# A change to a kernel

A Trainium2 kernel in raw Bass. Each change is traced through the code before it is run; then its result is given, and at the end why.

## The inputs

The reference program's inputs, by name, type and shape:

~~~text
x: float32 [4, 512, 128]
ctx_1024: float32 [4, 77, 128]
L0_xattn_Wq: float32 [128, 128]
L0_xattn_bq: float32 [128]
L0_xattn_Wk: float32 [128, 128]
L0_xattn_bk: float32 [128]
L0_xattn_Wv: float32 [128, 128]
L0_xattn_bv: float32 [128]
L0_xattn_Wo: float32 [128, 128]
L0_xattn_bo: float32 [128]
L0_ffn_w_router: float32 [8, 128]
L0_ffn_Wg: float32 [8, 256, 128]
L0_ffn_Wu: float32 [8, 256, 128]
L0_ffn_Wd: float32 [8, 128, 256]
L0_ffn_sg: float32 [256, 128]
L0_ffn_su: float32 [256, 128]
L0_ffn_sd: float32 [128, 256]
L1_attn_W_qkv: float32 [384, 128]
L1_xattn_ln_media_w: float32 [128]
L1_xattn_ln_media_b: float32 [128]
L1_xattn_ln_lat_w: float32 [128]
L1_xattn_ln_lat_b: float32 [128]
L1_xattn_Wq: float32 [128, 1024]
L1_xattn_bq: float32 [1024]
L1_xattn_Wkv: float32 [128, 2048]
L1_xattn_bkv: float32 [2048]
L1_xattn_Wout: float32 [1024, 128]
L1_xattn_bout: float32 [128]
L1_ffn_cn_w1: float32 [128, 128]
L1_ffn_cn_b1: float32 [128]
L1_ffn_cn_w2: float32 [128, 64]
L1_ffn_cn_b2: float32 [64]
L1_ffn_cn_w3: float32 [64, 32]
L1_ffn_cn_b3: float32 [32]
L1_ffn_cn_w4: float32 [32, 1]
L1_ffn_cn_b4: float32 [1]
L1_ffn_gc_w1: float32 [128, 64]
L1_ffn_gc_b1: float32 [64]
L1_ffn_gc_w2: float32 [64, 32]
L1_ffn_gc_b2: float32 [32]
L1_ffn_gc_w3: float32 [32, 1]
L1_ffn_gc_b3: float32 [1]
L1_ffn_adaptive_range: float32 [1]
~~~

## The kernel

This version passes the check below. Parts that the changes do not touch are left out, as marked.

~~~python
from contextlib import ExitStack
import concourse.bass as bass
from concourse import mybir
F32 = mybir.dt.float32
F32R = mybir.dt.float32r
U32 = mybir.dt.uint32
ACT = mybir.ActivationFunctionType
ALU = mybir.AluOpType
AX = mybir.AxisListType
P = 128
B, S, D = 4, 512, 128
NT = S // P
TILES = B * NT
CK = 77
NH = 16
DH = D // NH
DW = 64
INNER = NH * DW
NHP = NH // 2
PAIRS = B * NHP
KEYS = S + CK
KEYS_PAD = KEYS + 1
KB = (KEYS + P - 1) // P
E, HID = 8, 256
# ... lines 25 to 38 left out
LN_KEYS = ([("A", b) for b in range(B)] + [("media", 0)] + [("B", b) for b in range(B)]
           + [("C", b) for b in range(B)] + D_NORMS
           + [("E", b) for b in range(B)] + [("F", b) for b in range(B)])
LN = {key: n for n, key in enumerate(LN_KEYS)}
# ... lines 43 to 50 left out
        at = CK * h
# ... lines 52 to 89 left out
        for kind, b in between0(tt):
# ... lines 91 to 111 left out
        for kind, b in between0(tt):
# ... lines 113 to 128 left out
LA, LV = lane_a_tasks(), lane_v_tasks()
SLOTS = 2 * KB
STEPS = PAIRS
MAX_UNITS = {0: [0], 1: [1, 2], 2: [3, 4], 3: [5, 6], 4: [7], 5: [8, 9]}
OD_STEPS = {(0, 8): (1, 0), (0, 9): (1, 1), (2, 9): (2, 0), (3, 9): (2, 1), (5, 9): (3, 0), (6, 9): (3, 1)}
LAT_STEPS = {1: 1, 4: 2, 7: 3}
NORM_STEPS = {(p, slot): (i, b) for p, b in LAT_STEPS.items() for i, slot in enumerate((1, 3, 4, 6))}
def step_tasks(p):
    t = {}
    if p + 2 < PAIRS:
        t[0], t[3], t[5] = [("Q", p + 2)], [("K", p + 2)], [("Kt", p + 2)]
    if p + 1 < PAIRS:
        t[6] = [("c", p + 1)]
    b, hp = divmod(p, NHP)
    if b + 1 < B and hp >= NHP - KB:
        j = hp - (NHP - KB)
        t[2] = [("V", b + 1, 2 * j)]
        t[7] = [("V", b + 1, 2 * j + 1)]
    if b == 0 and hp < NHP - KB:
        for slot, j in ((2, 2 * hp), (7, 2 * hp + 1)):
            if j < KB:
                t[slot] = [("V", 0, 2 * j + 1)]
    if p:
        t[8] = [("oT", p - 1)]
    if b and hp == 0:
        t[9] = [("yE", b - 1)]
    for slot in range(8, SLOTS):
        if (p, slot) in OD_STEPS:
            t.setdefault(slot, []).append(("oD",) + OD_STEPS[p, slot])
    if p in LAT_STEPS:
        t.setdefault(9, []).append(("latT", LAT_STEPS[p]))
    return t
def splits(tasks, slot):
    now = [(key, 0) for key in tasks.get(slot, []) if key[0] in ("Q", "K", "Kt")]
    return ([(key, 1) for key in tasks.get(slot - 1, []) if key[0] in ("Q", "K")] + now
            + [(key, 1) for key, _ in now if key[0] == "Kt"])
PROLOGUE = ([("Q", 0), ("K", 0), ("Kt", 0), ("soft",), ("V", 0, 0), ("max", 0), ("max", 1), ("V", 0, 2), ("max", 2), ("max", 3),
             ("V", 0, 4), ("max", 4), ("max", 5), ("V", 0, 6), ("max", 6), ("max", 7), ("V", 0, 8), ("max", 8), ("max", 9),
             ("qT", 2), ("c", 0), ("kv", 2), ("Q", 1), ("qT", 3), ("K", 1), ("kv", 3), ("Kt", 1)])
EPILOGUE = [("oT", PAIRS - 1), ("yE", B - 1)]
def proj_tasks():
    t = [key for key in PROLOGUE if key[0] not in ("max", "soft", "qT")]
    for p in range(STEPS):
        for slot in range(SLOTS):
            t += step_tasks(p).get(slot, [])
    return {key: n for n, key in enumerate(t + EPILOGUE)}
PJ = proj_tasks()
def decoder(nc, x, ctx, wq0, bq0, wk0, bk0, wv0, bv0, wo0, bo0, w_router, w_g, w_u, w_d, s_g, s_u, s_d, w_qkv,
# ... lines 177 to 179 left out
    with es:
        def sb(name, shape, dt=F32):
            return es.enter_context(nc.sbuf_tensor(name, shape, dt))
        def sem(name):
            return es.enter_context(nc.semaphore(name))
# ... lines 185 to 187 left out
        XS = {"0": X_EVEN, "A": X_ODD, "B": X_EVEN, "C": X_ODD, "D": X_EVEN, "E": X_ODD}
        xt_at = nc.sbuf_base
        XT = sb("XT", [P, B, S])
# ... lines 191 to 198 left out
        MEDT = sb("MEDT", [P, B, KEYS_PAD - S])
        st = sb("st", [P, 2, NT, 6])
        mv = sb("mv", [P, len(LN), NT, 2])
        ve = sb("ve", [P, len(LN), NT])
        rs = sb("rs", [P, len(LN), NT])
# ... lines 204 to 210 left out
        iota = sb("iota", [P, E])
# ... lines 212 to 217 left out
        wrT = sb("wrT", [P, E])
        lnw = sb("lnw", [P, 4])
        wout1s = sb("wout1s", [P, INNER // P, D])
        b1s = sb("b1s", [P, 3, INNER // P])
# ... lines 222 to 236 left out
        lg = sb("lg", [P, B, NT, E])
        top = sb("top", [P, B, NT, E])
        topi = sb("topi", [P, B, NT, E], U32)
# ... lines 240 to 243 left out
        eq = sb("eq", [P, 2, NT, E])
        comb = sb("comb", [P, B, NT, E])
# ... lines 246 to 253 left out
        QA = [[sb(f"QA{r}{h}", [P, S], F32R) for h in range(2)] for r in range(3)]
        KA = [[sb(f"KA{r}{h}", [P, KEYS_PAD], F32R) for h in range(2)] for r in range(3)]
        QB = [[sb(f"QB{r}{h}", [P, S], F32R) for h in range(2)] for r in range(3)]
        KBt = [[sb(f"KB{r}{h}", [P, KEYS_PAD], F32R) for h in range(2)] for r in range(3)]
# ... lines 258 to 263 left out
        VXA = sb("VXA", [P, 2, KB, NH, DW + 1])
        NW = HB * EXPERTS * D
        vflat = VXA[:].rearrange("p a j h d -> p (a j h d)")
# ... lines 267 to 272 left out
        XHI = over("XHI", reg_at + 4 * (6400 - 2 * S), [P, 2, S])
        XLO = over("XLO", xt_at, [P, B, S])
        WQHI, WQLO = over("WQHI", big_at + 4 * 5184, [P, INNER]), over("WQLO", wq1_at, [P, INNER])
        MEDHI, MEDLO = over("MEDHI", big_at + 4 * 6208, [P, B, KEYS_PAD - S]), over("MEDLO", medt_at, [P, B, KEYS_PAD - S])
        WKVHI, WKVLO = over("WKVHI", big_at + 4 * 3072, [P, 2 * INNER]), over("WKVLO", reg_at + 4 * (6400 - 2 * INNER), [P, 2 * INNER])
        LATHI, LATLO = over("LATHI", x_odd_at, [P, B, S]), over("LATLO", xt_at, [P, B, S])
# ... lines 279 to 289 left out
        bv1b = BIG[:, 5120:5120 + NHP * P].rearrange("p (c n) -> p c n", c=NHP)
# ... lines 291 to 304 left out
        OT = REG[:, 0:NHP * S].rearrange("p (c n) -> p c n", c=NHP)
# ... lines 306 to 312 left out
        PS = es.enter_context(nc.psum_tensor("PS", [P, 8, 512], F32))
        def bank_a(n):
            return PS[:, 4 + n % 2, :]
        def bank_v(n):
            return PS[:, 6 + n % 2, :]
        x_in = [sem(f"x_in{b}") for b in range(B)]
        ctx_in, w0_in, moe_in, qkv_in, perc_in, cn_in, wkv_in = (sem(n) for n in ("ctx_in", "w0_in", "moe_in", "qkv_in", "perc_in", "cn_in", "wkv_in"))
        consts = sem("consts")
        a_full, a_free, v_full, v_free = (sem(n) for n in ("a_full", "a_free", "v_full", "v_free"))
        var_ready, rstd_ready, x_ready = sem("var_ready"), sem("rstd_ready"), sem("x_ready")
        dve_seq, act_seq = sem("dve_seq"), sem("act_seq")
        sq_ready, ss_ready, rn_ready, diag_ready = (sem(n) for n in ("sq_ready", "ss_ready", "rn_ready", "diag_ready"))
        dots_ready, sim_ready, exp_ready = sem("dots_ready"), sem("sim_ready"), sem("exp_ready")
        xr_ready = sem("xr_ready")
        wide_hi, wide_lo, lathi_ready, latlo_ready, med_ready = (sem(n) for n in ("wide_hi", "wide_lo", "lathi_ready", "latlo_ready", "med_ready"))
        uphi_ready, uplo_ready, xhi_ready, xlo_ready = (sem(n) for n in ("uphi_ready", "uplo_ready", "xhi_ready", "xlo_ready"))
        vbd_in, bv1_ready, setup_done = (sem(n) for n in ("vbd_in", "bv1_ready", "setup_done"))
        s0_ready, s0_sub, p0_ready = (sem(n) for n in ("s0_ready", "s0_sub", "p0_ready"))
        dl_ready, etop_ready = sem("dl_ready"), sem("etop_ready")
# ... lines 332 to 338 stand in the diff
        gs_ready, coef_ready, state_ready, out_sem = (sem(n) for n in ("gs_ready", "coef_ready", "state_ready", "out_sem"))
        block = es.enter_context(nc.Block())
        N_W0, N_MOE, N_QKV, N_PERC, N_CN = 16 * 8, 16 * 6, 16 * 2, 16 * 10, 16 * 15
        WIDE = ([(wq1s[:, 512 * n:512 * n + 512], WQHI[:, 512 * n:512 * n + 512], WQLO[:, 512 * n:512 * n + 512]) for n in range(2)]
                + [(MEDT[:], MEDHI[:], MEDLO[:])]
                + [(wkv1s[:, 512 * n:512 * n + 512], WKVHI[:, 512 * n:512 * n + 512], WKVLO[:, 512 * n:512 * n + 512]) for n in range(4)])
        N_CONST = 20
        N_VBD = 16 * len(value_pieces())
        N_POOL = 23
        N_E_OPERANDS = 20
        def xtile(k, b):
            return XS[k][:, NT * b:NT * b + NT, :]
        @block.sync
        def _(sp):
            for b in range(B):
                sp.dma_start(XS["0"][:, NT * b:NT * b + NT, :], x[b].rearrange("(t p) d -> p t d", p=P)).then_inc(x_in[b], 16)
            sp.dma_start(ctx_sb[:], ctx.rearrange("b k d -> k b d")).then_inc(ctx_in, 16)
            for dst, src in ((wq0s, wq0), (wk0s, wk0), (wv0s, wv0), (wo0s, wo0)):
                sp.dma_start(dst[:], src).then_inc(w0_in, 16)
            for n, src in enumerate((bq0, bk0, bv0)):
                sp.dma_start(b0s[:, n:n + 1], src.rearrange("(p a) -> p a", a=1)).then_inc(w0_in, 16)
            sp.dma_start(bo0s[:], bo0.partition_broadcast(P)).then_inc(w0_in, 16)
            ne = HB * E * P
            for dst, src, shared in ((wgT, w_g, s_g), (wuT, w_u, s_u), (wdT, w_d, s_d)):
                flat = dst.rearrange("p k d -> p (k d)")
                sp.dma_start(flat[:, 0:ne], src).then_inc(moe_in, 16)
# ... lines 365 to 367 left out
            for n, src in enumerate((med_w, med_b, lat_w, lat_b)):
                sp.dma_start(lnw[:, n:n + 1], src.rearrange("(p a) -> p a", a=1)).then_inc(perc_in, 16)
            sp.dma_start(wq1s[:], wq1).then_inc(perc_in, 16)
            sp.dma_start(wout1s[:], wout1).then_inc(perc_in, 16)
            sp.dma_start(b1s[:, 0, :], bq1).then_inc(perc_in, 16)
            sp.dma_start(b1s[:, 1, :], bkv1[:, 0:NHP]).then_inc(perc_in, 16)
            sp.dma_start(b1s[:, 2, :], bkv1[:, NHP:2 * NHP]).then_inc(perc_in, 16)
            sp.dma_start(bout1s[:], bout1.partition_broadcast(P)).then_inc(perc_in, 16)
            sp.wait_ge(consts, N_CONST)
            for dst, src in ((cn1, cw1), (cn2, cw2), (cn3, cw3), (gn1, gw1), (gn2, gw2)):
                sp.dma_start(dst[0:src.shape[0], 0:src.shape[1]], src).then_inc(cn_in, 16)
            sp.dma_start(w4col[:, 0:1], cw4).then_inc(cn_in, 16)
            sp.dma_start(w4col[:, 1:2], gw3).then_inc(cn_in, 16)
            for n, src in enumerate((cb1_, cb2_, cb3_)):
                sp.dma_start(cnb[0:src.shape[0], n:n + 1], src.rearrange("(p a) -> p a", a=1)).then_inc(cn_in, 16)
            sp.dma_start(cnb[:, 3:4], cb4_.partition_broadcast(P)).then_inc(cn_in, 16)
            for n, src in enumerate((gb1, gb2)):
                sp.dma_start(gnb[0:src.shape[0], n:n + 1], src.rearrange("(p a) -> p a", a=1)).then_inc(cn_in, 16)
            sp.dma_start(gnb[:, 2:3], gb3.partition_broadcast(P)).then_inc(cn_in, 16)
            sp.dma_start(ar1[:], arange.partition_broadcast(P)).then_inc(cn_in, 16)
            sp.wait_ge(v_free, LV["v0",] + 1)
# ... lines 389 to 393 left out
            for p in range(PAIRS):
                r = p % 3
                sp.wait_ge(pj_free, PJ["c", p] + 1)
                for h in range(2):
                    row = DW * (1 - h)
                    sp.dma_start(QB[r][h][row:row + 1, :].bitcast(F32).rearrange("a (t n) -> a t n", t=NT),
                                 crow[NT * h:NT * h + NT, p % 2, :]).then_inc(c_in[r], 16)
            for b in range(B):
                sp.wait_ge(x_ready, LN["F", b] + 1)
# ... lines 403 to 405 left out
        def _(pool):
# ... lines 407 to 417 left out
            pool.iota(topi[:, 0, 0, :], pattern=[[1, E]], base=0, channel_multiplier=0).then_inc(consts, 1)
# ... lines 419 to 431 left out
            def settled(ins):
                setup[0] += 1
                ins.then_inc(setup_done, 1)
                pool.wait_ge(setup_done, setup[0])
            def last_layers():
                pool.wait_ge(cn_in, N_CN)
                settled(pool.tensor_copy(cn4[0:32, :], w4col[:, 0:1].broadcast_to([32, P])))
                settled(pool.tensor_copy(gn3[:], w4col[:, 1:2].broadcast_to([32, P])))
            def rstd(key):
                n = LN[key]
                rows = CK if key[0] == "media" else P
                pool.wait_ge(var_ready, n + 1)
                pool.tensor_tensor(rs[0:rows, n, :], ve[0:rows, n, :], half_neg[0:rows, 0:NT], ALU.pow).then_inc(rstd_ready, 1)
# ... lines 445 to 448 left out
            settled(pool.tensor_copy(bv0b[:], b0s[:, 2:3].broadcast_to([P, P])))
            for r in range(3):
                for h in range(2):
                    lo = DW * (1 - h)
                    settled(pool.memset(QB[r][h][lo:lo + DW, :].bitcast(F32), 0.0))
                    settled(pool.memset(KBt[r][h][lo:lo + DW, :].bitcast(F32), 0.0))
            for r in range(3):
                for h in range(2):
                    lo = DW * (1 - h)
                    settled(pool.memset(KBt[r][h][lo:lo + 1, :].bitcast(F32), 1.0))
            for b in range(B):
                rstd(("A", b))
            rstd(("media", 0))
            pool.wait_ge(v_free, LV["cb0",] + 1)
            def residual0(b):
                pool.wait_ge(a_full, LA["xT", "B", b] + 1)
                pool.tensor_tensor(xtile("A", b), xtile("A", b), CB0[:].unsqueeze(1).broadcast_to([P, NT, D]), ALU.add).then_inc(xr_ready, 1)
            for b in range(B - 1):
                residual0(b)
            def split_x(b):
                pool.wait_ge(xhi_ready, b + 1)
                pool.wait_ge(v_full, LV["router", b] + 1)
                pool.tensor_tensor(XLO[:, b, :], XT[:, b, :], XHI[:, b % 2, :].bitcast(F32), ALU.subtract).then_inc(xlo_ready, 1)
            def split_w(e):
                pool.wait_ge(uphi_ready, e + 1)
                blocks = slice(HB * e, HB * e + HB)
# ... lines 475 to 480 left out
            def split_lat(b):
                pool.wait_ge(lathi_ready, b + 1)
                pool.tensor_tensor(LATLO[:, b, :], LATT[:, b, :], LATHI[:, b, :].bitcast(F32), ALU.subtract).then_inc(latlo_ready, 1)
            rstd(("B", 0))
# ... lines 485 to 488 left out
            rstd(("B", 1))
# ... lines 490 to 492 left out
            rstd(("B", 2))
            rstd(("B", 3))
            def invert(b):
                pool.wait_ge(ssq_ready, b + 1)
                pool.tensor_tensor(SSQ[b], SSQ[b], half_neg[:, 0:1].broadcast_to([P, NSQ]), ALU.pow).then_inc(pow_ready, 1)
            pool.memset(VXv[:, :, :, D:D + 1], 1.0).then_inc(vx_ones, 1)
            for b in range(B):
                rstd(("C", b))
                if b < 2:
                    split_x(b + 2)
                if b < B - 1:
                    invert(b)
                if b == 0:
                    for n in range(3):
                        split_wide(n)
            split_wide(3)
            split_wide(4)
            rstd(("D", 0))
            rstd(("lat", 0))
            split_lat(0)
            split_wide(5)
# ... lines 514 to 533 stand in the diff
        @block.scalar
        def _(act):
            def evac(key, dst, rows=P, cols=512, func=ACT.Copy, shape=None, **kw):
                n = LA[key]
                act.wait_ge(a_full, n + 1)
                src = bank_a(n)[0:rows, 0:cols]
                if shape:
                    src = src.rearrange(shape[0], **shape[1])
                act.activation(dst, src, func, **kw).then_inc(a_free, 1)
            act.wait_ge(consts, N_CONST)
            for b in range(B):
                act.wait_ge(x_in[b], 16)
                for t in range(NT):
                    tt = NT * b + t
                    act.activation(BIG[:, 2048 + 128 * tt:2048 + 128 * tt + 128], XS["0"][:, tt, :], ACT.Square,
                                   accum_out=ss[:, tt:tt + 1]).then_inc(sq_ready, 1)
            for b in range(B):
                evac(("xT", "A", b), XT[:, b, :])
            for b in range(B):
# ... lines 553 to 561 left out
            def queries0(b):
                evac(("qT0", b), QT0[:, b, :], func=ACT.Identity, bias=b0s[:, 0:1])
# ... lines 564 to 575 left out
            def split_w(e):
                if e == 0:
                    act.wait_ge(moe_in, N_MOE)
                blocks = slice(HB * e, HB * e + HB)
# ... lines 580 to 582 left out
            for tt in range(TILES):
                if tt >= 2:
                    act.wait_ge(v_full, LV["pv0", tt - 2] + 1)
# ... lines 586 to 595 left out
                for kind, b in between0(tt):
                    if kind == "cT":
                        evac(("cT", b), C0T[:, b, :])
                    elif kind == "x":
                        input0(b)
                    elif kind == "q":
                        queries0(b)
                    elif kind == "media":
                        act.wait_ge(perc_in, N_PERC)
                        evac(("mediaT",), MEDT[:, :, 0:CK], cols=B * CK, shape=("p (b k) -> p b k", {"k": CK}),
                             func=ACT.Identity, scale=lnw[:, 0:1], bias=lnw[:, 1:2])
                        act.wait_ge(a_free, LA["mediaT",] + 1)
                        act.activation(MEDT[:, :, CK:CK + 1], MEDT[:, :, CK - 1:CK], ACT.Copy).then_inc(med_ready, 1)
                    elif kind == "xC":
# ... lines 610 to 630 left out
            for n in range(B * EXPERTS * HB):
# ... lines 632 to 634 left out
                act.activation(SG[:, n % 4, :], PS[:, n % 2, :], ACT.Silu).then_inc(silu_ready, 1)
# ... lines 636 to 645 left out
                if n == HB * EXPERTS + 2:
                    act.wait_ge(v_full, LV["cb1",] + 1)
# ... lines 648 to 659 left out
            def soft_ln(b):
                act.wait_ge(spe_ready, 2 * b + 2)
                act.activation(QD[:, b], QD[:, b], ACT.Ln, bias=ones[:, 0:1])
                act.activation(KD[:, b], KD[:, b], ACT.Ln, bias=ones[:, 0:1]).then_inc(sp_ready, 1)
            def latents(b):
                evac(("latT", b), LATT[:, b, :], func=ACT.Identity, scale=lnw[:, 2:3], bias=lnw[:, 3:4])
# ... lines 666 to 670 left out
                soft_ln(b)
            last = B - 1
            evac(("qT", 0), QTD[:, 0, :])
            evac(("qT", 1), QTD[:, 1, :])
            act.wait_ge(v_full, LV["down", B - 1, E] + 1)
            act.wait_ge(wkv_in, 16)
            split_wide(3)
            split_wide(4)
            evac(("xT", "D", last), XT[:, last, :])
            qkv(last)
            act.wait_ge(ssq_ready, B)
            act.activation(SSQ[last], SSQ[last], ACT.Ln, scale=LN_SCALE).then_inc(act_seq, 1)
            act.wait_ge(act_seq, 1)
            act.activation(SSQ[last], SSQ[last], ACT.Exp, scale=-0.5, bias=lnb[:]).then_inc(lnorm_ready, 1)
            split_wide(5)
            split_wide(6)
            latents(0)
            def hi(key, h):
# ... lines 689 to 706 stand in the diff
            for key in PROLOGUE:
                if key[0] in ("Q", "K", "Kt"):
                    for h in range(2):
                        hi(key, h)
                elif key[0] == "soft":
                    for b in range(2, B):
                        soft_exp(b)
                    for b in range(2, B):
                        soft_ln(b)
                elif key[0] == "qT":
                    evac(key, QTD[:, key[1], :])
            for p in range(STEPS):
                tasks = step_tasks(p)
                for slot in range(SLOTS):
                    g = SLOTS * p + slot
                    j = slot % KB
                    rows = min(P, KEYS - P * j)
                    act.wait_ge(sw_ready, g + 1)
                    if g >= 4:
                        act.wait_ge(pv_ready, g - 3)
                    act.activation(PX[0:rows, g % 4, :], PS[0:rows, g % 2, :], ACT.Exp, scale=SCALE_W).then_inc(pw_ready, 1)
                    for key, h in splits(tasks, slot):
                        hi(key, h)
                    if slot == 1 and p - 1 in LAT_STEPS:
                        lat_lead(LAT_STEPS[p - 1])
# ... lines 732 to 735 left out
            global_layers = ((gact1[:], 64, ACT.Gelu, 1.0 / S, gnb[0:64, 0:1]), (gact2[:], 32, ACT.Gelu, 1.0, gnb[0:32, 1:2]),
# ... lines 737 to 739 left out
            for c, group, layer in [(c, group, layer) for c in range(CYCLES) for group in coupling_groups(c) for layer in range(4)]:
                dst, func, scale, bias = layers[layer]
                for b in group:
# ... lines 743 to 746 left out
                    evac(("cn", c, layer, b), dst[:, b, :], func=func, scale=scale, bias=bias)
                if c == 0 and layer < 3:
                    if layer == 2:
                        act.wait_ge(coef_ready, 1)
                    gdst, rows, func, scale, bias = global_layers[layer]
                    evac(("gn", layer), gdst, rows=rows, cols=B, func=func, scale=scale, bias=bias)
        @block.vector
        def _(dve):
# ... lines 755 to 759 left out
            def norm_stats(key, src, rows=P):
                n = LN[key]
                for t in range(NT):
                    ins = dve.bn_stats(out=st[0:rows, n % 2, t, :], in_=src[0:rows, t, :])
# ... lines 764 to 768 left out
            def norm_apply(key, src, dst, rows=P):
                n = LN[key]
                dve.wait_ge(rstd_ready, n + 1)
                for t in range(NT):
                    ins = dve.tensor_scalar(dst[0:rows, t, :], src[0:rows, t, :], mv[0:rows, n, t, 0:1], rs[0:rows, n, t:t + 1],
# ... lines 774 to 779 left out
            for b in range(B):
                dve.wait_ge(sq_ready, NT * (b + 1))
                cols = slice(NT * b, NT * b + NT)
# ... lines 783 to 787 left out
            def sims(b):
                for j in range(NT):
# ... lines 790 to 794 left out
                    if b >= 2:
                        dve.wait_ge(v_full, LV["oA", b - 2] + 1)
                    dve.tensor_tensor(EX[:, b % 2, j, :], PS[:, j, :], GX[:, n % 2, :], ALU.mult).then_inc(sim_ready, 1)
            def out_a(b):
                n = LV["oA", b]
                cols = slice(NT * b, NT * b + NT)
# ... lines 801 to 806 left out
                ins.then_inc(v_free, 1)
                dve.wait_ge(v_free, n + 1)
                link(dve.tensor_tensor(Y[:, b], Y[:, b], xtile("0", b), ALU.add))
                norm_stats(("A", b), Y[:, b])
            def context0():
                n = LV["k0",]
# ... lines 813 to 817 left out
                ins.then_inc(v_free, 1)
                n = LV["v0",]
                dve.wait_ge(v_full, n + 1)
                dve.tensor_copy(v0x[:, :, :, 0:DH], bank_v(n)[0:CK, :].rearrange("p (b h d) -> p b h d", b=B, h=NH)).then_inc(v_free, 1)
                n = LV["cb0",]
                dve.wait_ge(v_full, n + 1)
                dve.tensor_tensor(CB0[:], bank_v(n)[:, 0:D], bo0s[:], ALU.add).then_inc(v_free, 1)
# ... lines 825 to 836 left out
            def max_sub(tt):
                r = tt % 2
                dve.wait_ge(s0_ready, tt + 1)
                scores = PS[:, 0:HG, 0:HPG * CK].rearrange("p a (h k) -> p a h k", k=CK)
# ... lines 841 to 846 left out
            def y_b(b):
                n = LV["yB", b]
                dve.wait_ge(v_full, n + 1)
                dve.wait_ge(xr_ready, b + 1)
                dve.tensor_tensor(Y[:, b], bank_v(n).rearrange("p (t d) -> p t d", t=NT), xtile("A", b), ALU.add).then_inc(v_free, 1)
                dve.wait_ge(v_free, n + 1)
                norm_stats(("B", b), Y[:, b])
            def divide0(tt):
                b, t = divmod(tt, NT)
                n = LV["pv0", tt]
# ... lines 857 to 859 left out
                dve.tensor_tensor(C0[:, b, t, :].rearrange("p (h d) -> p h d", h=NH), o[:, :, 0:DH],
                                  r0[:, tt % 2, :].unsqueeze(2).broadcast_to([P, NH, DH]), ALU.mult).then_inc(v_free, 1)
            def route(b):
                n = LV["router", b]
                dve.wait_ge(v_full, n + 1)
                dve.tensor_copy(lg[:, b].rearrange("p t e -> p (t e)"), bank_v(n)[:, 0:NT * E]).then_inc(v_free, 1)
                dve.wait_ge(v_free, n + 1)
# ... lines 867 to 874 left out
            def combine(b):
# ... lines 876 to 879 left out
                for i in range(2):
                    ins = dve.tensor_tensor(eq[:, i], iota[:].unsqueeze(1).broadcast_to([P, NT, E]),
                                            topf[:, b, :, i].unsqueeze(2).broadcast_to([P, NT, E]), ALU.is_equal)
                link(ins)
                for i in range(2):
                    ins = dve.tensor_tensor(eq[:, i], eq[:, i], wtop[:, b, i, :].unsqueeze(2).broadcast_to([P, NT, E]), ALU.mult)
# ... lines 886 to 888 left out
            for tt in range(TILES):
# ... lines 890 to 894 left out
                    norm_apply(("B", tt // NT - 1), Y[:, tt // NT - 1], xtile("B", tt // NT - 1))
                for kind, b in between0(tt):
                    if kind == "y":
                        y_b(b)
                    elif kind == "route":
# ... lines 900 to 904 left out
            def gate(n):
# ... lines 906 to 908 left out
                if e_all >= 3:
                    dve.wait_ge(v_full, LV["down", (e_all - 3) // EXPERTS, (e_all - 3) % EXPERTS] + 1)
                dve.tensor_tensor(HX[:, e_all % 3, k, :], PS[:, 2 + n % 2, :], SG[:, n % 4, :], ALU.mult).then_inc(h_ready, 1)
# ... lines 912 to 924 left out
            def accumulate(e_all):
                b, e = divmod(e_all, EXPERTS)
                n = LV["down", b, e]
                dve.wait_ge(v_full, n + 1)
                if e == E:
                    dve.tensor_tensor(Y[:, b], bank_v(n).rearrange("p (t d) -> p t d", t=NT), Y[:, b], ALU.add).then_inc(v_free, 1)
                else:
# ... lines 932 to 934 left out
                    ins.then_inc(v_free, 1)
                dve.wait_ge(v_free, n + 1)
                if e == E:
# ... lines 938 to 945 left out
            for e_all in range(B * EXPERTS):
# ... lines 947 to 954 left out
                if e_all == 0:
                    norm_apply(("B", B - 1), Y[:, B - 1], xtile("B", B - 1))
                    combine(B - 2)
                    dve.wait_ge(perc_in, N_PERC)
                    dve.tensor_copy(bv1b, b1s[:, 2, :].unsqueeze(2).broadcast_to([P, NHP, P])).then_inc(bv1_ready, 1)
# ... lines 960 to 962 left out
                if e_all == BIAS_ROW:
                    n = LV["cb1",]
                    dve.wait_ge(v_full, n + 1)
                    dve.tensor_tensor(CB1[:], bank_v(n)[:, 0:D], bout1s[:], ALU.add).then_inc(v_free, 1)
            def gather_kv(b, kv, freed, n):
                dve.tensor_tensor(KVB[:, b, 0:D].rearrange("p (h d) -> p h d", h=NH), kv[:, 0:D].rearrange("p (h d) -> p h d", h=NH),
                                  hmask_s[:].unsqueeze(2).broadcast_to([P, NH, DH]), ALU.mult)
                dve.tensor_scalar_add(kse[:, b:b + 1], kv[:, D:D + 1], KSUM_EPS).then_inc(freed, 1)
# ... lines 971 to 984 left out
                    norm_apply(key, Y[:, b], xtile("D", b))
                else:
                    norm_apply(key, xtile("D", b), LAT[:, b])
            def latent_norm(i, b):
# ... lines 989 to 991 left out
                elif i == 1:
                    apply_d(("D", b))
                elif i == 2:
                    dve.wait_ge(x_ready, LN["D", b] + 1)
                    norm_stats(("lat", b), xtile("D", b))
                else:
                    apply_d(("lat", b))
            for b in range(2):
                n = LV["kv", b]
                dve.wait_ge(v_full, n + 1)
                gather_kv(b, bank_v(n), v_free, n)
            for h in range(2):
                n = LV["oD", 0, h]
                dve.wait_ge(v_full, n + 1)
                quotient_d(0, h, bank_v(n)).then_inc(v_free, 1)
                dve.wait_ge(v_free, n + 1)
            latent_norm(0, 0)
            sum_squares(B - 1)
            latent_norm(1, 0)
            latent_norm(2, 0)
            scale_qk(B - 1)
            latent_norm(3, 0)
            def lo(key, h):
# ... lines 1015 to 1021 stand in the diff
                elif kind == "K":
                    lead, dst, width, bias = KA[r][h][rows, 0:S], KBt[r][h][rows, 0:S], S, b1s[rows, 1, hp:hp + 1]
                else:
                    width = KEYS_PAD - S
                    lead, dst, bias = KA[r][h][rows, S:KEYS_PAD], KBt[r][h][rows, S:KEYS_PAD], b1s[rows, 1, hp:hp + 1]
                ins = dve.scalar_tensor_tensor(dst, PS[rows, 6 + n % 2, 0:width], bias, lead.bitcast(F32), ALU.add, ALU.subtract)
                if h == 1:
                    ins.then_inc(pj_free, 1)
            def value(key):
                _, b, u = key
                n = PJ[key]
                j, half = divmod(u, 2)
                rows = min(P, KEYS - P * j)
                if b < 2 and u == 0:
                    dve.wait_ge(setup_done, N_E_OPERANDS + b)
                dve.wait_ge(pj_full, n + 1)
                dve.tensor_copy(VXA[0:rows, b % 2, j, 8 * half:8 * half + 8, 0:DW],
                                PS[0:rows, 6 + n % 2, :].rearrange("p (h d) -> p h d", h=8)).then_inc(pj_free, 1)
            def c_rows(key):
                p = key[1]
                n = PJ[key]
                dve.wait_ge(pj_full, n + 1)
                if p >= 2:
                    dve.wait_ge(c_in[(p - 2) % 3], 32 * ((p - 2) // 3 + 1))
                dve.tensor_scalar_mul(crow[:, p % 2, :], PS[0:2 * NT, 6 + n % 2, 0:P], -1.0).then_inc(pj_free, 1)
            def task(key):
                kind = key[0]
                n = PJ[key]
                if kind == "V":
                    value(key)
                elif kind == "c":
                    c_rows(key)
                elif kind == "kv":
                    dve.wait_ge(pj_full, n + 1)
                    gather_kv(key[1], PS[:, 6 + n % 2, :], pj_free, n)
                elif kind == "oD":
                    _, b, h = key
                    dve.wait_ge(pj_full, n + 1)
                    quotient_d(b, h, PS[:, 6 + n % 2, :]).then_inc(pj_free, 1)
                    dve.wait_ge(pj_free, n + 1)
                elif kind == "latT":
                    dve.wait_ge(pj_full, n + 1)
                    dve.tensor_scalar(LATT[:, key[1], :], PS[:, 6 + n % 2, :], lnw[:, 2:3], lnw[:, 3:4], ALU.mult, ALU.add).then_inc(pj_free, 1)
                elif kind == "oT":
                    dve.wait_ge(pj_full, n + 1)
                    dve.tensor_copy(OT[:, key[1] % NHP, :], PS[:, 6 + n % 2, :]).then_inc(pj_free, 1)
                else:
                    b = key[1]
                    dve.wait_ge(pj_full, n + 1)
                    dve.wait_ge(xr_ready, B + b + 1)
                    dve.tensor_tensor(Y[:, b], PS[:, 6 + n % 2, :].rearrange("p (t d) -> p t d", t=NT), xtile("D", b), ALU.add).then_inc(pj_free, 1)
            def maxima(p, u):
# ... lines 1074 to 1076 left out
                if m < NT:
                    dve.tensor_reduce(mxm[:, p % 2, h, m:m + 1], PS[:, 2 + g % 2, :], AX.X, ALU.max).then_inc(mu_free, 1)
                else:
                    dve.tensor_reduce(mxt[:, p % 2, h, :], PS[:, 2 + g % 2, 0:NT * (KEYS_PAD - S)].rearrange("p (t k) -> p t k", t=NT),
# ... lines 1081 to 1083 left out
            def head_out(head):
                p, h = divmod(head, 2)
                b = p // NHP
                o = PS[:, 4 + head % 2, 0:NT * (DW + 1)].rearrange("p (t d) -> p t d", t=NT)
                dve.wait_ge(pv_ready, KB * (head + 1))
                link(dve.reciprocal(rden[:, head % 2, :], o[:, :, DW]))
                if p >= 2:
                    dve.wait_ge(pj_full, PJ["oT", p - 2] + 1)
                dve.tensor_tensor(CT[:, p % 2, :, DW * h:DW * h + DW], o[:, :, 0:DW],
                                  rden[:, head % 2, :].unsqueeze(2).broadcast_to([P, NT, DW]), ALU.mult).then_inc(on_ready, 1)
            for key in PROLOGUE:
                if key[0] == "max":
                    maxima(0, key[1])
                elif key[0] in ("Q", "K", "Kt"):
                    for h in range(2):
                        lo(key, h)
                elif key[0] in ("soft", "qT"):
# ... lines 1101 to 1103 left out
            for p in range(STEPS):
                tasks = step_tasks(p)
                for slot in range(SLOTS):
                    if p + 1 < PAIRS:
                        for u in MAX_UNITS.get(slot, []):
                            maxima(p + 1, u)
                    if slot == 0 and p:
                        head_out(2 * p - 1)
                    if slot == KB:
                        head_out(2 * p)
                    for key, h in splits(tasks, slot - 1):
                        lo(key, h)
                    if (p, slot) in NORM_STEPS:
                        latent_norm(*NORM_STEPS[p, slot])
                    if p % NHP == 1 and p > 1:
                        b = p // NHP - 1
                        if slot == 7:
                            dve.wait_ge(pj_free, PJ["yE", b] + 1)
                            norm_stats(("E", b), Y[:, b])
                        elif slot == 8:
                            norm_apply(("E", b), Y[:, b], xtile("E", b))
                    for key in tasks.get(slot, []):
                        if key[0] not in ("Q", "K", "Kt"):
# ... lines 1127 to 1134 left out
            dve.wait_ge(pj_free, PJ["yE", B - 1] + 1)
            norm_stats(("E", B - 1), Y[:, B - 1])
            norm_apply(("E", B - 1), Y[:, B - 1], xtile("E", B - 1))
# ... lines 1138 to 1143 left out
            def back(b):
                n = LV["back", b]
                dve.wait_ge(v_full, n + 1)
                dve.tensor_tensor(Y[:, b], bank_v(n).rearrange("p (t d) -> p t d", t=NT), xtile("E", b), ALU.add).then_inc(v_free, 1)
                dve.wait_ge(v_free, n + 1)
# ... lines 1149 to 1151 left out
            for c in range(CYCLES):
                for b in range(B):
# ... lines 1154 to 1158 left out
                    n = LV["twist", c, b]
                    dve.wait_ge(v_full, n + 1)
                    dve.tensor_tensor(CP[:, b, :], CP[:, b, :], bank_v(n), ALU.mult).then_inc(v_free, 1)
                    dve.wait_ge(v_free, n + 1)
# ... lines 1163 to 1167 left out
        def _(pe):
# ... lines 1169 to 1173 left out
            def lane_v(key, emit):
                n = LV[key]
                if n >= 2:
                    pe.wait_ge(v_free, n - 1)
                emit(bank_v(n)).then_inc(v_full, 1)
            def mm(dst, lhsT, rhs, start=True, stop=True, **kw):
                return pe.matmul(dst, lhsT, rhs, start=start, stop=stop, **kw)
            def product(dst, a_hi, a_lo, b_hi, b_lo):
                mm(dst, a_hi, b_hi, stop=False)
                mm(dst, a_hi, b_lo, start=False, stop=False)
                return mm(dst, a_lo, b_hi, start=False)
            def transposes(srcs, rows=P):
                def emit(bank):
                    for n, src in enumerate(srcs):
                        ins = pe.transpose(bank[0:src.shape[1], rows * n:rows * n + rows], src, ident[0:rows, 0:rows])
# ... lines 1189 to 1196 left out
            def dots(b):
# ... lines 1198 to 1200 left out
                for j in range(NT):
                    if b:
                        pe.wait_ge(sim_ready, NT * (b - 1) + j + 1)
                    mm(PS[:, j, :], XT[:, b, P * j:P * j + P], XT[:, b, :]).then_inc(dots_ready, 1)
# ... lines 1205 to 1232 left out
            def input0(b):
                pe.wait_ge(x_ready, LN["A", b] + 1)
# ... lines 1235 to 1238 left out
            def input_c(b):
                pe.wait_ge(x_ready, LN["B", b] + 1)
                lane_a(("xT", "C", b), transposes(tiles_of(xtile("B", b))))
            def route(b):
                pe.wait_ge(a_free, LA["xT", "C", b] + 1)
                pe.wait_ge(qkv_in, N_QKV)
                def router(bank):
                    for t in range(NT):
                        ins = mm(bank[:, E * t:E * t + E], XT[:, b, P * t:P * t + P], wrT[:])
                    return ins
                lane_v(("router", b), router)
            def scores0(tt):
# ... lines 1251 to 1254 left out
                else:
                    pe.wait_ge(v_free, LV["k0",] + 1)
                for g in range(HG):
                    rows = slice(P // HG * g, P // HG * (g + 1))
                    ins = mm(PS[:, g, 0:HPG * CK], QT0[rows, b, P * t:P * t + P], KBD[rows, b].rearrange("p h k -> p (h k)"))
# ... lines 1260 to 1276 left out
            def c_t(b):
                pe.wait_ge(v_free, LV["pv0", NT * b + NT - 1] + 1)
# ... lines 1279 to 1289 left out
            for tt in range(TILES):
# ... lines 1291 to 1295 left out
                for kind, b in between0(tt):
                    if kind == "cT":
                        c_t(b)
                    elif kind == "x":
                        input0(b)
                    elif kind == "q":
                        queries0(b)
                    elif kind == "y":
                        y_b(b)
                    elif kind == "media":
                        pe.wait_ge(x_ready, LN["media", 0] + 1)
                        lane_a(("mediaT",), transposes([ctxn[:, b, :] for b in range(B)], rows=CK))
                    elif kind == "xC":
                        input_c(b)
                    elif kind == "route":
# ... lines 1311 to 1315 left out
            def up(e_all):
# ... lines 1317 to 1322 left out
                for k in range(HB):
# ... lines 1324 to 1326 left out
                    product(PS[:, n % 2, :], UPHI[:, 0, HB * e + k, :], UPLO[:, 0, HB * e + k, :], *parts).then_inc(g_ready, 1)
                    if n >= 2:
                        pe.wait_ge(h_ready, n - 1)
                    product(PS[:, 2 + n % 2, :], UPHI[:, 1, HB * e + k, :], UPLO[:, 1, HB * e + k, :], *parts).then_inc(u_ready, 1)
# ... lines 1331 to 1340 left out
            def bias_row():
                pe.wait_ge(bv1_ready, 1)
                pe.wait_ge(perc_in, N_PERC)
                def emit(bank):
                    for c in range(NHP):
                        ins = mm(bank[:, 0:D], bv1b[:, c, :], wout1s[:, c, :], start=c == 0, stop=c == NHP - 1)
                    return ins
                lane_v(("cb1",), emit)
            def input_d(b):
                pe.wait_ge(x_ready, LN["C", b] + 1)
# ... lines 1351 to 1380 left out
            def latents(b):
                pe.wait_ge(x_ready, LN["lat", b] + 1)
# ... lines 1383 to 1388 left out
            for b in range(2):
                turn_q(b)
                lane_v(("kv", b), lambda bank: sum_kv(b, bank))
# ... lines 1392 to 1398 left out
            pe.wait_ge(v_free, LV["oD", 0, 1] + 1)
            pe.wait_ge(silu_ready, B * EXPERTS * HB)
            pe.wait_ge(wide_lo, 5)
            def s_wide(p, slot):
                g = SLOTS * p + slot
                h, j = divmod(slot, KB)
# ... lines 1405 to 1408 left out
                if slot == 0:
# ... lines 1410 to 1412 left out
                dst = PS[0:rows, g % 2, :]
                mm(dst, KA[r][h][:, P * j:P * j + rows], QA[r][h][:], stop=False)
                mm(dst, KBt[r][h][:, P * j:P * j + rows], QB[r][h][:], start=False).then_inc(sw_ready, 1)
            def pv(g):
                p, slot = divmod(g, SLOTS)
                h, j = divmod(slot, KB)
                b, hp = divmod(p, NHP)
                head = 2 * p + h
                rows = min(P, KEYS - P * j)
                pe.wait_ge(pw_ready, g + 1)
                if j == 0 and head >= 2:
                    pe.wait_ge(on_ready, head - 1)
                if j == 0 and hp == 0 and h == 0:
                    pe.wait_ge(pj_free, PJ["V", b, 2 * KB - (1 if b else 2)] + 1)
                if j == 0 and h == 0 and p == NHP // 2:
                    pe.wait_ge(pj_free, PJ["V", 0, 2 * KB - 1] + 1)
                for t in range(NT):
                    ins = mm(PS[:, 4 + head % 2, (DW + 1) * t:(DW + 1) * (t + 1)], PX[0:rows, g % 4, P * t:P * t + P],
                             VXA[0:rows, b % 2, j, 2 * hp + h, :], start=j == 0 and t == 0, stop=j == KB - 1, skip_group_check=True)
                ins.then_inc(pv_ready, 1)
            def max_unit(p, u):
# ... lines 1434 to 1440 stand in the diff
                if m < NT:
                    mm(PS[:, 2 + g % 2, :], QA[r][h][:, P * m:P * m + P], KA[r][h][:, 0:S]).then_inc(mu_full, 1)
                else:
                    w = KEYS_PAD - S
                    for t in range(NT):
                        ins = mm(PS[:, 2 + g % 2, w * t:w * t + w], QA[r][h][:, P * t:P * t + P], KA[r][h][:, S:KEYS_PAD])
                    ins.then_inc(mu_full, 1)
            def task(key):
                n = PJ[key]
                if n >= 2:
                    pe.wait_ge(pj_free, n - 1)
                bank = PS[:, 6 + n % 2, :]
                kind = key[0]
                if kind in ("Q", "K", "Kt"):
                    b, hp = divmod(key[1], NHP)
                    pe.wait_ge(latlo_ready, b + 1)
                    cols = slice(P * hp, P * hp + P)
                    if kind == "Q":
                        ins = product(bank, WQHI[:, cols], WQLO[:, cols], LATHI[:, b, :], LATLO[:, b, :])
                    elif kind == "K":
                        ins = product(bank, WKVHI[:, cols], WKVLO[:, cols], LATHI[:, b, :], LATLO[:, b, :])
                    else:
                        ins = product(bank[:, 0:KEYS_PAD - S], WKVHI[:, cols], WKVLO[:, cols], MEDHI[:, b, :], MEDLO[:, b, :])
                elif kind == "V":
                    _, b, u = key
                    pe.wait_ge(latlo_ready, b + 1)
                    pe.wait_ge(wide_lo, 7)
                    j, half = divmod(u, 2)
                    cols = slice(INNER + 512 * half, INNER + 512 * half + 512)
# ... lines 1470 to 1472 left out
                elif kind == "kv":
                    ins = sum_kv(key[1], bank)
                elif kind == "oD":
# ... lines 1476 to 1479 left out
                elif kind == "latT":
                    b = key[1]
                    pe.wait_ge(x_ready, LN["lat", b] + 1)
                    for t in range(NT):
                        ins = pe.transpose(bank[:, P * t:P * t + P], LAT[:, b, t, :], ident[:])
                elif kind == "c":
# ... lines 1486 to 1488 left out
                elif kind == "oT":
# ... lines 1490 to 1493 left out
                else:
                    b = key[1]
                    pe.wait_ge(pj_free, PJ["oT", NHP * b + NHP - 1] + 1)
                    for t in range(NT):
                        for c in range(NHP):
                            ins = mm(bank[:, P * t:P * t + P], OT[:, c, P * t:P * t + P], wout1s[:, c, :], start=c == 0, stop=c == NHP - 1)
                ins.then_inc(pj_full, 1)
            for key in PROLOGUE:
                if key[0] == "max":
                    max_unit(0, key[1])
                elif key[0] == "soft":
                    continue
                elif key[0] == "qT":
# ... lines 1507 to 1509 left out
            for p in range(STEPS):
                tasks = step_tasks(p)
                for slot in range(SLOTS):
                    s_wide(p, slot)
                    if p + 1 < PAIRS:
                        for u in MAX_UNITS.get(slot, []):
                            max_unit(p + 1, u)
                    if SLOTS * p + slot:
                        pv(SLOTS * p + slot - 1)
                    for key in tasks.get(slot, []):
                        task(key)
            pv(SLOTS * STEPS - 1)
            task(EPILOGUE[0])
            def input_f(b):
                pe.wait_ge(x_ready, LN["E", b] + 1)
                lane_a(("xT", "F", b), transposes(tiles_of(xtile("E", b))))
# ... lines 1526 to 1536 left out
            for c, group, layer in [(c, group, layer) for c in range(CYCLES) for group in coupling_groups(c) for layer in range(4)]:
                w, src = layers[layer]
                if c == 0 and layer == 3:
                    pe.wait_ge(pj_free, len(PJ))
                for b in group:
# ... lines 1542 to 1544 left out
                    elif c == 0 and layer == 0:
# ... lines 1546 to 1550 left out
                    lane_a(("cn", c, layer, b), lambda bank: mm(bank, w[:], src[:, b, :]))
# ... lines 1552 to 1571 left out
def kernel(**inputs):
# ... lines 1573 to 1593 left out
    args.append(nc.dram_tensor("out", (B, S, D), F32, kind="ExternalOutput").ap())
# ... lines 1595 to 1597 left out
~~~

## The check

Each version is built for the chip and then run in the instruction-level simulator with its race detector on. The run must end, and the outputs must be finite and agree with the reference within bounds. A version can fail by a data race, a semaphore race, a deadlock, NaN or inf, wrong values, a read of memory that it has not written, or a refusal by the build. The simulator fills memory that was never written with NaN and refuses most reads of bytes that still belong to an earlier tile. The race detector takes semaphore waits and drains, with what follows from them, as order. Queue order serves between TensorE's matmuls and transposes, except in the row-tile case below; on another engine it does not order a compute instruction's write after an earlier compute instruction's read, whatever the distance. It also counts as data races, when nothing orders them, two engines on one PSUM bank and 32-partition quadrant, reads included; two matmuls from different row tiles of one tiling mode into one bank and quadrant; and two Pool instructions in which different Q7 cores both read or both write the same 16 partitions, the cores being counted from each operand's start partition. A wait on an engine's compute instruction covers its earlier compute instructions. Most reads of SBUF or PSUM bytes last written under another tensor's name are refused, padding included.

## Change 1, to the kernel above

~~~diff
--- before.py
+++ after.py
@@ -332,7 +332,7 @@
         g_ready, u_ready, silu_ready, h_ready = (sem(n) for n in ("g_ready", "u_ready", "silu_ready", "h_ready"))
         vx_ones, sqq_ready, ssq_ready, lnorm_ready, pow_ready, qkn_ready, spe_ready, sp_ready, kvb_ready = (
             sem(n) for n in ("vx_ones", "sqq_ready", "ssq_ready", "lnorm_ready", "pow_ready", "qkn_ready", "spe_ready", "sp_ready", "kvb_ready"))
-        pj_full, pj_free, hi_ready = (sem(n) for n in ("pj_full", "pj_free", "hi_ready"))
+        pj_full, pj_free, hi_ready, twin_ready = (sem(n) for n in ("pj_full", "pj_free", "hi_ready", "twin_ready"))
         mu_full, mu_free, cm_ready = (sem(n) for n in ("mu_full", "mu_free", "cm_ready"))
         c_in = [sem(f"c_in{r}") for r in range(3)]
         sw_ready, pw_ready, pv_ready, on_ready = (sem(n) for n in ("sw_ready", "pw_ready", "pv_ready", "on_ready"))
@@ -514,20 +514,53 @@
             split_wide(6)
             pool.wait_ge(v_full, LV["down", B - 1, E] + 1)
             settled(pool.memset(VXA[:, 0, :, :, DW:DW + 1], 1.0))
-            pool.wait_ge(pj_full, PJ["kv", B - 1] + 1)
-            settled(pool.memset(VXA[:, 1, :, :, DW:DW + 1], 1.0))
-            pool.wait_ge(v_free, LV["cb1",] + 1)
-            for b in range(B):
-                if b:
-                    rstd(("D", b))
-                    rstd(("lat", b))
-                    split_lat(b)
+            def twins(key):
+                kind, p = key
+                r = p % 3
+                for h in range(2):
+                    own, other = slice(DW * h, DW * h + DW), slice(DW * (1 - h), DW * (1 - h) + DW)
+                    pool.wait_ge(hi_ready, 6 * p + {"Q": 0, "K": 2, "Kt": 4}[kind] + h + 1)
+                    if kind == "Q":
+                        dst, src = QB[r][h][own, :], QA[r][h][own, :]
+                    elif kind == "K":
+                        dst, src = KA[r][h][other, 0:S], KA[r][h][own, 0:S]
+                    else:
+                        dst, src = KA[r][h][other, S:KEYS_PAD], KA[r][h][own, S:KEYS_PAD]
+                    pool.tensor_copy(dst, src.bitcast(F32)).then_inc(twin_ready, 1)
+                    pool.wait_ge(twin_ready, 6 * p + {"Q": 0, "K": 2, "Kt": 4}[kind] + h + 1)
+            def residual1(b):
                 pool.wait_ge(x_ready, LN["lat", b] + 1)
                 pool.tensor_tensor(xtile("D", b), xtile("D", b), CB1[:].unsqueeze(1).broadcast_to([P, NT, D]), ALU.add).then_inc(xr_ready, 1)
+                pool.wait_ge(xr_ready, B + b + 1)
+            def rstd_alone(key):
+                rstd(key)
+                pool.wait_ge(rstd_ready, LN[key] + 1)
+            for key in PROLOGUE:
+                if key[0] in ("Q", "K", "Kt"):
+                    twins(key)
+                elif key == ("kv", B - 1):
+                    pool.wait_ge(pj_full, PJ["kv", B - 1] + 1)
+                    settled(pool.memset(VXA[:, 1, :, :, DW:DW + 1], 1.0))
+            pool.wait_ge(v_free, LV["cb1",] + 1)
+            residual1(0)
+            for p in range(STEPS):
+                for slot in range(SLOTS):
+                    for key in step_tasks(p).get(slot, []):
+                        if key[0] in ("Q", "K", "Kt"):
+                            twins(key)
+                    if p in LAT_STEPS:
+                        if slot == 1:
+                            rstd_alone(("D", LAT_STEPS[p]))
+                        elif slot == 4:
+                            rstd_alone(("lat", LAT_STEPS[p]))
+                        elif slot == 8:
+                            residual1(LAT_STEPS[p])
+                    if p - 1 in LAT_STEPS and slot == 2:
+                        split_lat(LAT_STEPS[p - 1])
+                        pool.wait_ge(latlo_ready, LAT_STEPS[p - 1] + 1)
+                    if p % NHP == 1 and p > 1 and slot == 7:
+                        rstd_alone(("E", p // NHP - 1))
             last_layers()
-            for p in range(STEPS):
-                if p % NHP == 1 and p > 1:
-                    rstd(("E", p // NHP - 1))
             rstd(("E", B - 1))
             for b in range(B):
                 rstd(("F", b))
@@ -689,18 +722,17 @@
                 kind, p = key
                 r, hp = p % 3, p % NHP
                 n = PJ[key]
-                own, other = slice(DW * h, DW * h + DW), slice(DW * (1 - h), DW * (1 - h) + DW)
+                own = slice(DW * h, DW * h + DW)
                 act.wait_ge(pj_full, n + 1)
                 if p >= 3 and kind == "Q" and h == 0:
                     act.wait_ge(sw_ready, SLOTS * (p - 2))
                 if kind == "Q":
-                    dsts, width, bias = (QA[r][h][own, :], QB[r][h][own, :]), S, b1s[own, 0, hp:hp + 1]
+                    dst, width, bias = QA[r][h][own, :], S, b1s[own, 0, hp:hp + 1]
                 elif kind == "K":
-                    dsts, width, bias = (KA[r][h][own, 0:S], KA[r][h][other, 0:S]), S, b1s[own, 1, hp:hp + 1]
+                    dst, width, bias = KA[r][h][own, 0:S], S, b1s[own, 1, hp:hp + 1]
                 else:
-                    dsts, width, bias = (KA[r][h][own, S:KEYS_PAD], KA[r][h][other, S:KEYS_PAD]), KEYS_PAD - S, b1s[own, 1, hp:hp + 1]
-                for dst in dsts:
-                    act.activation(dst, PS[own, 6 + n % 2, 0:width], ACT.Identity, bias=bias).then_inc(hi_ready, 1)
+                    dst, width, bias = KA[r][h][own, S:KEYS_PAD], KEYS_PAD - S, b1s[own, 1, hp:hp + 1]
+                act.activation(dst, PS[own, 6 + n % 2, 0:width], ACT.Identity, bias=bias).then_inc(hi_ready, 1)
             def lat_lead(b):
                 act.wait_ge(pj_free, PJ["latT", b] + 1)
                 act.activation(LATHI[:, b, :], LATT[:, b, :], ACT.Copy).then_inc(lathi_ready, 1)
@@ -1015,7 +1047,7 @@
                 kind, p = key
                 r, hp = p % 3, p % NHP
                 n = PJ[key]
-                dve.wait_ge(hi_ready, 12 * p + {"Q": 0, "K": 4, "Kt": 8}[kind] + 2 * h + 2)
+                dve.wait_ge(hi_ready, 6 * p + {"Q": 0, "K": 2, "Kt": 4}[kind] + h + 1)
                 rows, other = slice(DW * h, DW * h + DW), slice(DW * (1 - h), DW * (1 - h) + DW)
                 if kind == "Q":
                     lead, dst, width, bias = QA[r][h][rows, :], QA[r][h][other, :], S, b1s[rows, 0, hp:hp + 1]
@@ -1434,7 +1466,7 @@
                 h, m = divmod(u, 5)
                 g, r = 10 * p + u, p % 3
                 if u == 0:
-                    pe.wait_ge(hi_ready, 12 * (p + 1))
+                    pe.wait_ge(twin_ready, 6 * (p + 1))
                     pe.wait_ge(pj_free, PJ["Kt", p] + 1)
                 if g >= 2:
                     pe.wait_ge(mu_free, g - 1)
~~~

### Trace

1. Hunks in order.
- Hunk 1 adds the semaphore `twin_ready`.
- Hunk 2 (Pool) adds `twins`, which copies into `QB[r][h][own]` and `KA[r][h][other]`, and interleaves `rstd`, `residual1` and `split_lat` with the step loop and the second `VXA` memset with the prologue. It touches `hi_ready`, `twin_ready`, `xr_ready`, `rstd_ready`, `latlo_ready`, `setup_done`, `pj_full` and `v_free`.
- Hunk 3 (ScalarE `hi`) drops the second activation, so `hi_ready` rises 6 per pair instead of 12.
- Hunk 4 (VectorE `lo`) rescales its `hi_ready` wait.
- Hunk 5 (TensorE `max_unit`) waits on `twin_ready` at `6 * (p + 1)`.

2. Counts. `splits` gives ScalarE the order Q h0 (slot 0), Q h1 (slot 1), K h0 (3), K h1 (4), Kt h0 and Kt h1 (5). For p=0 `hi_ready` runs 1..6, for p=2 13..18, for p=31 187..192. `6 * p + {0,2,4}[kind] + h + 1` gives those numbers in `lo` and in `twins`. `twin_ready` follows the same order, each copy waits on its own value, and `max_unit(31, 0)` waits for 192. One engine increments each semaphore, so every wait has a single increment that meets it.

3. `setup_done`. The printed setup gives 1 + 12 + 6 = 19. The first `VXA` memset is 20 and the second 21, matching `N_E_OPERANDS + b`. `twins` does not call `settled`, and `last_layers` gives 22 and 23, equal to `N_POOL = 23`. The counts agree.

4. Prologue cycle? Pool runs twins Q0, K0, Kt0, then `pool.wait_ge(pj_full, PJ["kv", 2]...)` does not occur, since only `("kv", B - 1)` = kv 3 matches. The order is twins Q1, K1, wait for kv 3, memset, twins Kt1. TensorE's `("max", 0)` needs `twin_ready` 6, which needs only Q0..Kt0, earlier on every queue. Kv 3 needs `pj_free` of Q1, raised by `lo`, which waits on `hi_ready` only. `value(("V", 1, 0))` needs `setup_done` 21 at step p=3, long after. No cycle forms here.

5. Step-loop cycle? At p=1, Pool runs twins Q3 (slot 0), `rstd_alone(("D", 1))`, twins K3 (slot 3), `rstd_alone(("lat", 1))`, twins Kt3, `residual1(1)`. VectorE has `NORM_STEPS` at slots 1, 3, 4, 6: stats D, apply D, stats lat, apply lat. Apply D at slot 3 needs Pool past twins Q3, which needs ScalarE slot 1; that depends on TensorE slots 0 and 1 only. Apply lat at slot 6 needs Pool past twins K3, which needs ScalarE slot 4, hence `s_wide(1, 4)` and `pv_ready`. TensorE's slot 4 depends on VectorE work up to slot 4, which precedes slot 6. `split_lat(1)` at p=2 slot 2 needs `lat_lead` at ScalarE slot 1 of p=2, after the latT task of p=1 slot 9. TensorE waits `latlo_ready` 2 first at `("V", 1, 0)` in p=3. Steps 4 and 7 repeat this pattern. For p=9, `rstd_alone(("E", 0))` sits at slot 7 beside VectorE's `norm_stats` at slot 7, and `rstd_ready` order stays D1, lat1, D2, lat2, D3, lat3, E0. `max_unit(p + 1, 0)` at slot 0 needs Kt(p+1) twins from slot 5 of the step before. The Pool waits ahead of those are met by slot 4 of that step. The body of `latent_norm(0, b)` is left out. The printed waits are satisfiable.

6. Write-after-read on the twin destinations. Twins for pair p overwrite buffers read by `s_wide(p - 3, ...)`. `hi` has `act.wait_ge(sw_ready, SLOTS * (p - 2))` before Q h0: for p=3 that is 10, all of pair 0. Pool waits on the `hi_ready` raised after it, so the order carries over. Readers: `max_unit` waits `twin_ready`, and `s_wide(p, 0)` follows `max_unit(p, 0)` on the TensorE queue. Against VectorE: `lo` for Q writes `QA[r][h][other]` and reads `QA[r][h][rows]`, while Pool reads `QA[own]` and writes `QB[own]`. For K, `lo` writes `KBt` and Pool writes `KA[other]`. The writes are disjoint, and the shared access is two SBUF reads. The DMA into `QB[r][h][row]` uses `row = DW * (1 - h)`, the other half.

7. Pool neighbours. The race detector flags two unordered Pool instructions in which different cores both read or both write the same 16 partitions, with cores counted from each operand's start. A twin with h=1 starts at partition 64, so its core 0 handles partitions 64..79. Every twin is followed by `pool.wait_ge(twin_ready, ...)`, and `rstd_alone`, `residual1` and the in-loop `split_lat` each end on their own semaphore. The `xr_ready` value is `B + b + 1`, the one VectorE's yE task already uses. Before the first twin stands `settled(pool.memset(VXA[:, 0, ...]))`. A wait on an engine's compute instruction covers its earlier compute instructions, so `split_lat(0)` and `split_wide(5)`, `(6)` are closed by it. After the loop, the last Pool item is `rstd_alone(("E", 2))` at p=25 or the twins for pair 31 at p=29, both waited on.

8. Removed waits. The old code had `pool.wait_ge(v_free, LV["cb1",] + 1)` before the loop and `pool.wait_ge(x_ready, LN["lat", b] + 1)` in it. Both are kept, ahead of `residual1(0)` and inside it. `last_layers` moves later. Its consumer's wait is partly left out, and Pool reaches it without depending on any work after the steps.

9. Operand legality. Both operands of each twin are SBUF, so the GpSimd ban on PSUM does not apply. `dst` is `F32R` and the source is `bitcast(F32)`; `split_x` writes `XLO` and `split_lat` writes `LATLO` from Pool, but the dtype default of `over` is left out. For K and Kt the copy moves partitions 0..63 to 64..127 or back. Could that be refused? The Trainium skill, "GPSIMD Engine Reference", says core k owns partitions 16k..16k+15 for ordinary compute. The check itself describes cores as counted from each operand's start partition, which admits an operand starting at 64 and a different start for source and destination. Starts are 0 or 64 with 64 partitions, and the widths are 512 and 78, equal on both sides. The Trainium skill does not say whether the builder accepts a Pool `tensor_copy` with an fp32r output and shifted partitions, so this is the open point.

10. Values and initialisation. The twin copies bytes that `hi` already wrote under `QA` or `KA`, over the same column ranges `0:S` and `S:KEYS_PAD`. The old second activation produced the same rounded value from the same PSUM source and bias. Rounding an already rounded value again leaves it unchanged. Each destination is written under its own name before `max_unit` and `s_wide` read it.

11. Weighing. Counts agree, no wait cycle was found, and no unordered pair appears on Pool or across engines. The riskiest new access is the twin write into `KA[r][h][other]`, read by TensorE. It is closed by `pe.wait_ge(twin_ready, 6 * (p + 1))` on the read side and by `act.wait_ge(sw_ready, SLOTS * (p - 2))` on the overwrite side. The remaining possibility is a build refusal of the partition-shifted fp32r copy, which the printed lines do not establish. The forecast is a pass.

Verdict before the run: it passes the check (chance of passing: 70 in 100).

### Result

The version passed the check. It also gave the right result on a Trainium2 chip.

## Why change 1 passed

A near version failed with a data race:

~~~text
RaceCondition: Serialization hazard (Pool instruction with Q7 core 0 writing SBUF partitions 64-79 then Pool instruction with Q7 core 4 writing SBUF partitions 64-79): the earlier instruction is Pool instruction #102 and engine Pool is only synchronized with Pool instructions through #99 when the current instruction issues; two Q7 cores both reading, or both writing, the same 16 SBUF partitions at the same time can corrupt data and hang the Pool engine (seen on trn2 hardware). Make the Pool engine wait for the earlier instruction's completion before it issues the current one.
Earlier instruction:
[cut]
~~~

From that version to this one:

~~~diff
--- before.py
+++ after.py
@@ -528,7 +528,12 @@
                         dst, src = KA[r][h][other, S:KEYS_PAD], KA[r][h][own, S:KEYS_PAD]
                     pool.tensor_copy(dst, src.bitcast(F32)).then_inc(twin_ready, 1)
+                    pool.wait_ge(twin_ready, 6 * p + {"Q": 0, "K": 2, "Kt": 4}[kind] + h + 1)
             def residual1(b):
                 pool.wait_ge(x_ready, LN["lat", b] + 1)
                 pool.tensor_tensor(xtile("D", b), xtile("D", b), CB1[:].unsqueeze(1).broadcast_to([P, NT, D]), ALU.add).then_inc(xr_ready, 1)
+                pool.wait_ge(xr_ready, B + b + 1)
+            def rstd_alone(key):
+                rstd(key)
+                pool.wait_ge(rstd_ready, LN[key] + 1)
             for key in PROLOGUE:
                 if key[0] in ("Q", "K", "Kt"):
@@ -546,13 +551,14 @@
                     if p in LAT_STEPS:
                         if slot == 1:
-                            rstd(("D", LAT_STEPS[p]))
+                            rstd_alone(("D", LAT_STEPS[p]))
                         elif slot == 4:
-                            rstd(("lat", LAT_STEPS[p]))
+                            rstd_alone(("lat", LAT_STEPS[p]))
                         elif slot == 8:
                             residual1(LAT_STEPS[p])
                     if p - 1 in LAT_STEPS and slot == 2:
                         split_lat(LAT_STEPS[p - 1])
+                        pool.wait_ge(latlo_ready, LAT_STEPS[p - 1] + 1)
                     if p % NHP == 1 and p > 1 and slot == 7:
-                        rstd(("E", p // NHP - 1))
+                        rstd_alone(("E", p // NHP - 1))
             last_layers()
             rstd(("E", B - 1))
~~~

The weak place is Pool, where `twins` adds 64-partition copies among full-width instructions. The check and the message state the rule: two unordered Pool instructions race when different Q7 cores both read or both write the same 16 partitions, with cores counted from each operand's start. A twin whose `dst` starts at partition 64 (Q h=1, K and Kt h=0) has core 0 writing 64-79. A 128-partition write has core 4 there.

The near version had no wait after the twins or after `residual1`. Its message reports core 0, then core 4, both writing 64-79. On trn2 this has been seen to corrupt data and hang the engine, as the message says; the near version was not run on a chip. The pair is not named. It is likely a prologue twin followed by the `VXA[:, 1, ...]` memset or by `residual1(0)`. `pool.wait_ge(twin_ready, 6 * p + ... + h + 1)` closes that order. `pool.wait_ge(xr_ready, B + b + 1)` and the waits on `rstd_ready` and `latlo_ready` close the reverse order, full-width then twin; each alone was not run.

The Trainium skill, "GPSIMD Engine Reference", agrees that consecutive Pool instructions are no barrier between cores.

The trace in hindsight. The forecast was right. Step 7 decided it: every twin and each in-loop full-width Pool instruction ends on a wait for its own semaphore. Step 11 ranked the TensorE read of `KA[r][h][other]` riskiest, but the near version failed on the Pool pair.

Step 7 is inexact in "A twin with h=1 starts at partition 64": its source does, but the K and Kt twins with h=1 write from partition 0, and those with h=0 write from partition 64.

Steps 3, 5, 8 and 9 rested partly on left-out lines: the earlier Pool setup, `latent_norm(0, b)`, the consumer of `last_layers`, and `over`. The build and the chip run settle step 9's doubt: the partition-shifted `F32R` copy on Pool is accepted and gave right values. The fixed map in step 9, core k on partitions 16k..16k+15, is false as a general rule: cores are counted from the operand's start partition, and that map is only the case of start 0.

To carry over. When a Pool instruction with an operand starting at partition 64 is placed among 128-partition Pool instructions, check, in both orders, that a Pool wait that covers the earlier one, or an explicit drain, stands between any two in which different Q7 cores both read or both write the same 16 partitions.
